# A change to a kernel

A Trainium2 kernel in raw Bass. Each change is traced through the code before it is run; then its result is given, and at the end why.

## The inputs

The reference program's inputs, by name, type and shape:

~~~text
L0_attn_z: float32 [4, 1024, 256]
L0_attn_ln_scale: float32 [256]
L0_attn_ln_bias: float32 [256]
L0_attn_w_qkv: float32 [256, 768]
L0_attn_w_proj: float32 [256, 256]
L0_attn_b_proj: float32 [256]
L0_ffn_index_b: int32 [512]
L0_ffn_index_t: int32 [512]
L0_ffn_sw1: float32 [128, 256]
L0_ffn_sb1: float32 [128]
L0_ffn_sw2: float32 [128, 256]
L0_ffn_sb2: float32 [128]
L0_ffn_sw3: float32 [256, 128]
L0_ffn_sb3: float32 [256]
L0_ffn_s_ln_g: float32 [128]
L0_ffn_s_ln_b: float32 [128]
L0_ffn_sg_w: float32 [1, 256]
L0_ffn_sg_b: float32 [1]
L0_ffn_eg_w: float32 [8, 256]
L0_ffn_eg_b: float32 [8]
L0_ffn_exp_bias: float32 [8]
L0_ffn_ew1: float32 [8, 128, 256]
L0_ffn_eb1: float32 [8, 128]
L0_ffn_ew2: float32 [8, 128, 256]
L0_ffn_eb2: float32 [8, 128]
L0_ffn_ew3: float32 [8, 256, 128]
L0_ffn_eb3: float32 [8, 256]
L0_ffn_sel_ln_g: float32 [128]
L0_ffn_sel_ln_b: float32 [128]
~~~

## The kernel

This version passes the check below. Parts that the changes do not touch are left out, as marked.

~~~python
import struct
from contextlib import ExitStack
import concourse.bass as bass
from concourse import mybir
P = 128
B, N, D = 4, 1024, 256
H, HD = 16, 16
E, F = 8, 128
M = 512
NT = N // P
KD = D // P
EPS = 1e-5
GH = 4
G = H // GH
HALF = 512
NH = N // HALF
HU = G * NH
QT = HALF // P
KR = 3 * HD
KM = KR + 2
VS = HD + 1
VW = 32
MT = M // P
PRODUCTS = [(0, 0), (1, 0), (0, 1), (2, 0), (1, 1), (0, 2)]
STACK = [(par, r // 3 * 4, 64 * par + r % 3 * HD, k, q) for r, (k, q) in enumerate(PRODUCTS) for par in range(2)]
ONES = struct.unpack("<f", struct.pack("<HH", 0x3F80, 0x3F80))[0]
SL = HU * NT
NS = B * SL
LEAD = 12
SLOTS = NS + LEAD + 3
# ... lines 31 to 45 left out
D_AT = (43, 51, 14, 19)
ROWS = 16 * (1 + GH)
def ring_order():
# ... lines 49 to 51 left out
        w, tau = divmod(t, SL)
# ... lines 53 to 68 left out
    last = B - 1
# ... lines 70 to 76 left out
RING = [item for t in range(-1, SLOTS + 1) for item in RING_AT[t]]
R_INDEX = {item: i for i, item in enumerate(RING)}
# ... lines 79 to 81 left out
    return key[0] in BY_ACT or key[0] in ADDED and key[1] < B - 1
# ... lines 83 to 97 left out
def build(nc, x, ln_params, w_q, w_k, w_v, w_proj, b_proj, index_b, index_t, sw12, sb12, sw3, sb3,
# ... lines 99 to 107 left out
    with ExitStack() as ctx:
        def sb(name, shape, dt=f32):
            return ctx.enter_context(nc.sbuf_tensor(name, shape, dt))
        def sem(name):
            return ctx.enter_context(nc.semaphore(name))
        x_sb = sb("x_sb", [P, NT, D])
        zn = sb("zn", [P, NT, D])
        zT = sb("zT", [P, KD, N])
        yT = sb("yT", [P, KD, N])
        x1 = sb("x1", [P, NT, D])
        hid = sb("hid", [P, NT, D])
        yA = sb("yA", [P, KD, N])
        sums = sb("sums", [P, NH, HALF])
        total = sb("total", [P, NH, GH * HALF // P])
        over = sb("over", [P, NH, GH * HALF // P])
        act = sb("act", [P, NT, F])
        qkf = sb("qkf", [P, N])
        resid = sb("resid", [P, N])
        parts = sb("parts", [P, 2, 3, N], bf16)
        qp = sb("qp", [P, NH, H, HALF], bf16)
        kp = sb("kp", [P, H, N], bf16)
        vaug = sb("vaug", [P, 2, NT, VS * H + VW - VS + 1])
        prob = sb("prob", [P, 2, GH, HALF])
        oT = sb("oT", [P, 2, HALF])
        wq = sb("wq", [P, KD, D])
        wk = sb("wk", [P, KD, D])
        wv = sb("wv", [P, KD, D])
        wp = sb("wp", [P, KD, D])
        w12 = sb("w12", [P, KD, 2 * F])
        w3 = sb("w3", [P, 1, D])
        wg = sb("wg", [P, KD, 1 + E])
# ... lines 139 to 145 left out
        lnp = sb("lnp", [P, 2, KD])
        hln = sb("hln", [P, 4])
        mhalf = sb("mhalf", [P, NT])
        ident = sb("ident", [P, P])
        iota = sb("iota", [P, E])
        iotai = sb("iotai", [P, E], i32)
        mx = sb("mx", [P, 2, GH * QT * 2])
        nm = sb("nm", [P, 2, GH * QT])
        mp = sb("mp", [GH * QT, 2, 2, P], bf16)
# ... lines 155 to 178 left out
        ohT = qkf[0:E, 0:M]
        ohTb = qkf[:, M:M + M // 2].bitcast(bf16)
        pickb = resid[:, HALF:N].bitcast(bf16).rearrange("p (e n) -> p e n", e=E)
        xg, xgn = (yA[:, i, :].rearrange("p (t d) -> p t d", d=D) for i in range(2))
        pick = qkf[0:E, :].rearrange("p (e n) -> p e n", e=E)
# ... lines 184 to 189 stand in the diff
        kflat = kp[:, :, :].rearrange("p h n -> p (h n)").bitcast(f32)
        we12 = kflat[:, 0:KD * E * 2 * F].rearrange("p (k e f) -> p k e f", k=KD, e=E)
        we3 = kflat[:, KD * E * 2 * F:KD * E * 2 * F + E * D].rearrange("p (e d) -> p e d", e=E)
        mout = resid[:, 0:D]
        fixed = resid[0:2, 0:HALF].bitcast(bf16)
# ... lines 195 to 200 stand in the diff
        s_fixed = sem("fixed_rows_filled")
        s_scale0 = sem("first_scale")
        s_zhalf = sem("first_half_normalized")
        s_k0 = sem("first_keys_stacked")
        s_q0 = sem("first_queries_stacked")
# ... lines 206 to 215 left out
        r_full = sem("ring_filled")
# ... lines 217 to 234 left out
        s_mrow = [sem("maxima_rows_even"), sem("maxima_rows_odd")]
        s_av = sem("value_product_step")
        s_oT = sem("output_evacuated")
        s_total = [sem("sums_spread_first_half"), sem("sums_spread_second_half")]
        s_over = [sem("reciprocals_stored_first_half"), sem("reciprocals_stored_second_half")]
# ... lines 240 to 245 stand in the diff
        s_hc = sem("hidden_chain")
        s_res = sem("result_ready")
        s_x1st = sem("x1_stored")
        s_out = sem("out_stored")
        s_idx = sem("index_steps")
# ... lines 251 to 270 left out
        def expert_bank(i):
            return sbuf2[1][:, i * HALF:(i + 1) * HALF].rearrange("p (t d) -> p t d", t=2)
        def routing(e):
            return sbuf2[0][:, e % 2 * HALF:(e % 2 + 1) * HALF]
# ... lines 275 to 280 left out
        const_loads = [
            (bproj[:, :], b_proj.partition_broadcast(P)),
            (wp[:, :, :], w_proj.rearrange("(k p) n -> p k n", p=P)),
# ... lines 284 to 296 left out
        PACK = [16 * len(STACK), 16 * len(STACK) * NH]
# ... lines 298 to 305 left out
        def _(sp):
            def load_x(b):
                sp.dma_start(x_sb[:, :, :], x_tiles[b, :, :, :]).then_inc(s_xin, 16)
            def pack_step(b, c, i):
                for n in range(3 * i, 3 * i + 3):
                    if n in (0, len(STACK)):
                        sp.wait_ge(s_third, 2 * KD * b + c + (n > 0) + 1)
                        if b > 0:
                            sp.wait_ge(s_av, SL * (b - 1) + (SL // 2 if c < 2 else SL))
                    par, plane, row, k, q = STACK[n if n < len(STACK) else (n - len(STACK)) // NH]
                    rows, h0, src = slice(row, row + HD), c // 2 * 8 + plane, slice(par * 64, par * 64 + 64)
                    if n < len(STACK):
                        sp.dma_start(kp[rows, h0:h0 + 4, :], parts[src, 0, k, :]).then_inc(s_pack[0], 16)
                    else:
                        qh = n % NH
                        sp.dma_start(qp[rows, qh, h0:h0 + 4, :],
                                     parts[src, 1, q, qh * HALF:(qh + 1) * HALF]).then_inc(s_pack[1], 16)
            def result_rows(u):
# ... lines 324 to 339 stand in the diff
                sp.wait_ge(s_recip, u + 1)
                sp.dma_start(over_dram[u, :].rearrange("(p n) -> p n", p=P), over[:, u % NH, :]).then_inc(s_over[u % NH], 16)
            def reciprocals_in(u):
                b, g, qh = u // HU, u % HU // NH, u % NH
                n = 4 * b + 2 * (g // 2) + qh
                row = GH * HD * (g % 2)
                sp.wait_ge(s_over[qh], 16 * (u // NH + 1))
                if g % 2 == 0 and n >= 2:
                    sp.wait_ge(s_div, n - 1)
                sp.dma_start(sums[row:row + GH * HD, qh, :],
                             over_dram[u, :].rearrange("(i o n) -> i o n", i=GH, o=1).to_broadcast([GH, HD, HALF]))\
                  .then_inc(s_rows[qh], 16)
            sp.dma_start(x_sb[:, 0:4, :], x_tiles[0, :, 0:4, :]).then_inc(s_xhalf, 16)
            sp.dma_start(x_sb[:, 4:8, :], x_tiles[0, :, 4:8, :]).then_inc(s_xin, 16)
            for dst, src in first_loads:
                sp.dma_start(dst, src).then_inc(s_first, 16)
            sp.wait_ge(s_src, 1)
            for par in range(2):
                for h in (0, 8):
                    first = plane_of(h, 1)
                    sp.dma_start(kp[64 * par + KR:64 * par + KM, first:first + 4, :],
                                 fixed[:, :].rearrange("p (o n) -> p o n", o=1).to_broadcast([2, 4, N]))                      .then_inc(s_fixed, 16)
            sp.dma_start(idx_in[:, 0, :], index_b.rearrange("(p c) -> p c", p=P)).then_inc(s_idxin, 16)
            sp.dma_start(idx_in[:, 1, :], index_t.rearrange("(p c) -> p c", p=P)).then_inc(s_idxin, 16)
            for dst, src in const_loads:
                sp.dma_start(dst, src).then_inc(s_const, 16)
            sp.wait_ge(s_part, 2)
            for part in range(2):
                if part == 1:
                    sp.wait_ge(s_second, 1)
                for par, plane, row, k, q in LARGEST:
                    if k == part:
                        sp.dma_start(kp[row:row + HD, plane:plane + 4, :], parts[par * 64:par * 64 + 64, 0, k, :])\
                          .then_inc(s_k0, 16)
            sp.wait_ge(s_part, 4)
            for part in range(2):
                if part == 1:
                    sp.wait_ge(s_second, 2)
                for par, plane, row, k, q in LARGEST:
                    if par == 1 and q == part:
                        sp.dma_start(qp[row:row + HD, 0, plane:plane + 4, :],
                                     parts[par * 64:par * 64 + 64, 1, q, 0:HALF]).then_inc(s_q0, 16)
            sp.wait_ge(s_third, 1)
            for par, plane, row, k, q in REST:
                sp.dma_start(kp[row:row + HD, plane:plane + 4, :], parts[par * 64:par * 64 + 64, 0, k, :])\
                  .then_inc(s_pack[0], 16)
            sp.wait_ge(s_third, 2)
            for par, plane, row, k, q in REST:
                sp.dma_start(qp[row:row + HD, 0, plane:plane + 4, :], parts[par * 64:par * 64 + 64, 1, q, 0:HALF])\
                  .then_inc(s_pack[1], 16)
            for par, plane, row, k, q in STACK:
                sp.dma_start(qp[row:row + HD, 1, plane:plane + 4, :], parts[par * 64:par * 64 + 64, 1, q, HALF:N])\
# ... lines 392 to 395 left out
            for t in range(SLOTS):
                w, tau = divmod(t, SL)
                if tau in MT_AT and 0 <= t // 8 - 1 < B * HU:
                    u = t // 8 - 1
                    g, qh = u % HU // NH, u % NH
                    sp.wait_ge(rv_free, TAKEN["mt", u][1] + 1)
                    first = plane_of(g * GH, 1)
                    for par in range(2):
                        for j in range(2):
                            row = 64 * par + KR + j
                            sp.dma_start(qp[row:row + 1, qh, first:first + 2, :],
                                         mp[GH // 2 * QT * par:GH // 2 * QT * (par + 1), u % 2, j, :])\
# ... lines 408 to 414 stand in the diff
                    if t == first + 4 and u < B * HU - 1:
                        reciprocals_in(u)
                if w < B and 12 <= tau < 24:
                    pack_step(w, 2, tau - 12)
                if w + 1 < B and 46 <= tau < 58:
# ... lines 420 to 426 left out
                if 1 <= w < B and tau == 32:
                    sp.wait_ge(s_x1, w)
                    sp.dma_start(x1_tiles[w - 1, :, :, :], x1[:, :, :]).then_inc(s_x1st, 16)
                if tau == 33 and w + 2 < B:
                    if w == 0:
                        sp.wait_ge(s_norm["z"], 2)
                    load_x(w + 2)
# ... lines 434 to 439 stand in the diff
                if w == B and tau == 11:
                    sp.wait_ge(s_res, B - 1)
                    sp.dma_start(out_tiles[B - 2, :, :, :], hid[:, :, :]).then_inc(s_out, 16)
            last = B - 1
            sp.wait_ge(s_av, NS)
            sp.dma_start(we12, ew12.rearrange("(k p) e f -> p k e f", p=P)).then_inc(s_we, 16)
            sp.dma_start(we3, ew3).then_inc(s_we, 16)
            for i in range(2):
                sp.wait_ge(s_x1, B + i)
                sp.dma_start(x1_tiles[last, :, 4 * i:4 * i + 4, :], x1[:, 4 * i:4 * i + 4, :]).then_inc(s_x1st, 16)
            sp.wait_ge(s_res, B)
            sp.dma_start(out_tiles[last, :, :, :], hid[:, :, :]).then_inc(s_out, 16)
# ... lines 452 to 455 left out
        def _(pool):
            nc.gpsimd.memset(mhalf[:, :], -0.5).then_inc(s_half, 1)
            nc.gpsimd.memset(ident[:, :], 0.0)
            nc.gpsimd.iota(iotai[:, :], pattern=[[1, E]], base=0, channel_multiplier=0).then_inc(s_iota, 1)
            pool.wait_ge(s_iota, 1)
            nc.gpsimd.affine_select(out=ident[:, :], in_=ident[:, :], compare_op=ALU.not_equal, fill=1.0,
# ... lines 462 to 465 left out
            nc.gpsimd.memset(vaug[:, :, :, 0:VS * H].rearrange("p a t (h c) -> p (a t) h c", c=VS)[:, :, :, HD:VS],
# ... lines 467 to 474 left out
            def rstd_of(k, n, t0, T, a):
                pool.wait_ge(s_mean[k], n + 1)
                step(nc.gpsimd.tensor_scalar(lv[k][:, t0:t0 + T], mv[k][:, t0:t0 + T, 1], 1.0, EPS, ALU.mult, ALU.add))
                nc.gpsimd.tensor_tensor(rstd[k][:, a, t0:t0 + T], lv[k][:, t0:t0 + T], mhalf[:, 0:T], ALU.pow)\
                    .then_inc(s_rstd[k], 1)
            def mean_of(k, n, a, width):
                half = st6[k == "z"]
                mean0, sq0, mean1, sq1 = half[:, :, 1], half[:, :, 2], half[:, :, 4], half[:, :, 5]
# ... lines 483 to 486 left out
                nc.gpsimd.tensor_scalar(neg[k][:, a, :], sum_m[:, :], -0.5, 0.0, ALU.mult, ALU.add)
                nc.gpsimd.tensor_scalar(sum_q[:, :], sum_q[:, :], 1.0 / width, 0.0, ALU.mult, ALU.add)
                step(nc.gpsimd.tensor_tensor(dif_q[:, :], dif_m[:, :], dif_m[:, :], ALU.mult))
                step(nc.gpsimd.tensor_scalar(dif_q[:, :], dif_q[:, :], 0.25, 0.0, ALU.mult, ALU.add))
                nc.gpsimd.tensor_tensor(mv[k][:, :, 1], sum_q[:, :], dif_q[:, :], ALU.add).then_inc(s_mean[k], 1)
            def neg_of(k, a):
                step(nc.gpsimd.tensor_scalar(neg[k][:, a, :], mv[k][:, :, 0], -1.0, 0.0, ALU.mult, ALU.add))
            def scaled(dst, src, k, a, scale, width):
                for t in range(NT):
                    ins = nc.gpsimd.tensor_scalar(dst[:, t, 0:width], src[:, t, 0:width], neg[k][:, a, t:t + 1],
                                                  scale[:, t:t + 1], ALU.add, ALU.mult)
                return ins
            def z_chain(b):
# ... lines 500 to 509 left out
                if b >= 3:
                    pool.wait_ge(r_full, R_INDEX["x", b - 3, 3] + 1)
                scaled(zn, x_sb, "z", a, r12, D).then_inc(s_norm["z"], 1)
            def z_with_bias(b):
# ... lines 514 to 518 left out
                scaled(x1, x_sb, "z", a, rstd["z"][:, a, :], D).then_inc(s_zs, 1)
                pool.wait_ge(s_zs, b + 1)
                nc.gpsimd.tensor_tensor(x1[:, :, :], x1[:, :, :],
                                        bproj[:, :].rearrange("p (o d) -> p o d", o=1).to_broadcast([P, NT, D]),
                                        ALU.add).then_inc(s_zb, 1)
            def add(kind, b, i):
# ... lines 525 to 527 left out
                t = slice(2 * i, 2 * i + 2)
                if kind == "p":
                    nc.gpsimd.tensor_tensor(x1[:, t, :], x1[:, t, :], zn[:, t, :], ALU.add).then_inc(s_added[kind], 1)
                else:
                    nc.gpsimd.tensor_tensor(hid[:, t, :], hid[:, t, :], {"h": b12, "w": b3}[kind][:, :]
                                            .rearrange("p (o d) -> p o d", o=1).to_broadcast([P, 2, D]),
                                            ALU.add).then_inc(s_added[kind], 1)
            def over_sums(b, kk, qh):
                u = HU * b + (2 * kk + 1) * NH + qh
                cols = slice(qh * HALF, (qh + 1) * HALF)
                pool.wait_ge(s_rows[qh], ROWS * (u // NH + 1))
                nc.gpsimd.tensor_tensor(yA[:, kk, cols], yA[:, kk, cols], sums[:, qh, :], ALU.mult).then_inc(s_div, 1)
            def residual(b, c):
                n = 2 * KD * b + c
# ... lines 542 to 545 left out
            def split(b, c):
                n = 2 * KD * b + c
                pool.wait_ge(s_resid, n + 1)
                nc.gpsimd.tensor_scalar(parts[:, c % 2, 1, :], resid[:, :], 1.0, 0.0, ALU.mult, ALU.add)\
# ... lines 550 to 559 left out
            step(nc.gpsimd.tensor_scalar(lv2[:, :], mv["z"][:, :, 1], 1.0 + EPS, EPS * EPS, ALU.mult, ALU.add))
# ... lines 561 to 566 left out
            for t in range(SLOTS):
                w, tau = divmod(t, SL)
                if tau == (4 if w == 0 else 3) and w < B:
                    residual(w, 2)
                    split(w, 2)
                if tau == (11 if w == 0 else 4) and w + 1 < B:
                    z_chain(w + 1)
# ... lines 574 to 579 stand in the diff
                    pool.wait_ge(s_rstd["f"], w - 1)
                    scaled(hid, hid, "f", 0, rstd["f"][:, 0, :], D).then_inc(s_norm["f"], 1)
                    pool.wait_ge(s_norm["f"], w - 1)
                    nc.gpsimd.tensor_tensor(hid[:, :, :], hid[:, :, :], x1[:, :, :], ALU.add).then_inc(s_res, 1)
                if 1 <= w <= B and tau == (15 if w < B else 2):
                    z_with_bias(w - 1)
                if tau in D_AT:
                    kk, qh = divmod(D_AT.index(tau), NH)
                    if 0 <= w - kk and w - kk < B and (w, qh) != (B, 1):
                        over_sums(w - kk, kk, qh)
# ... lines 590 to 592 left out
                if 1 <= w < B and tau == 25:
# ... lines 594 to 596 left out
                    scaled(x1, x1, "y", 0, rstd["y"][:, 0, :], D).then_inc(s_norm["y"], 1)
                    pool.wait_ge(s_norm["y"], w)
                    nc.gpsimd.tensor_tensor(x1[:, :, :], x1[:, :, :], x_sb[:, :, :], ALU.add).then_inc(s_x1, 1)
                if w + 1 < B and tau == 35:
                    split(w + 1, 0)
                if 1 <= w < B and tau == 36:
# ... lines 603 to 605 left out
                    if w + 1 < B:
                        pool.wait_ge(r_full, R_INDEX["z", w + 1, 3] + 1)
                    scaled(zn, x1, "x", 0, rstd["x"][:, 0, :], D).then_inc(s_norm["x"], 1)
# ... lines 609 to 621 left out
            pool.wait_ge(s_third, 2 * KD * B)
            nc.gpsimd.memset(resid[:, HALF:N], 0.0)
# ... lines 624 to 632 left out
            pool.wait_ge(r_full, R_INDEX["p", B - 1, 3] + 1)
# ... lines 634 to 658 left out
        def _(sc):
            def take_r(*key):
                sc.wait_ge(r_full, R_INDEX[key] + 1)
# ... lines 662 to 667 left out
            def ring_item(key):
                kind, b = key[0], key[1]
                if kind == "z":
                    i = key[2]
                    if i == 0 and b == 1:
                        sc.wait_ge(s_lead, 4)
                    elif i == 0 and b > 1:
                        sc.wait_ge(r_full, R_INDEX["qk", b - 1, 3, 1] + 1)
                    evac_T(zT, key, i, lnp[:, 0, i // NH:i // NH + 1], lnp[:, 1, i // NH:i // NH + 1])
                elif kind == "qk":
                    c, h = key[2], key[3]
                    n = 2 * KD * b + c
                    half = slice(h * HALF, (h + 1) * HALF)
                    i = NH * (c - 2) + h
                    if n >= 2 and b == 0:
                        sc.wait_ge(s_lead, i + 1)
# ... lines 684 to 686 left out
                    if h == 0 and n >= 1:
                        sc.wait_ge(s_resid, n)
                    if h == 0 and n >= 2:
                        sc.wait_ge(s_third, n - 1)
                        sc.wait_ge(s_pack[c % 2], packed(c % 2, n // 2))
                        if n == 2:
                            sc.wait_ge(s_k0, K0)
                        if n == 3:
                            sc.wait_ge(s_q0, Q0)
                    nc.scalar.activation(qkf[:, half], src[:, :], ACT.Copy).then_inc(taken, 1)
                    sc.wait_ge(taken, count)
                    nc.scalar.activation(parts[:, c % 2, 0, half], qkf[:, half], ACT.Copy).then_inc(s_part, 1)
                elif kind == "v":
                    i = key[2]
                    src = take_r(*key)
                    if i == 0 and b >= 2:
                        sc.wait_ge(s_av, SL * (b - 1))
                    if i == 0 and b == 0:
                        sc.wait_ge(s_vset, 1)
# ... lines 706 to 710 left out
                elif kind == "u":
                    evac_T(yT, key, key[2], hln[:, 0:1], hln[:, 1:2])
                elif kind in ADDED:
                    src = take_r(*key)
                    if kind == "p" and key[2] == 0:
                        sc.wait_ge(r_full, R_INDEX["z", min(b + 2, B - 1), 3] + 1)
                    elif kind == "h" and key[2] == 0 and b > 0:
                        sc.wait_ge(s_out, 16 * b)
                    elif kind == "w" and key[2] == 0:
                        sc.wait_ge(s_hc, 4 * b + 4)
                    dst = zn if kind == "p" else hid
                    nc.scalar.activation(dst[:, 2 * key[2]:2 * key[2] + 2, :].rearrange("p t d -> p (t d)"), src[:, :],
# ... lines 723 to 726 left out
            sc.wait_ge(s_half, 1)
            nc.scalar.activation(ex2[:, 0, :], mhalf[:, 0:2], ACT.Exp)
            sc.wait_ge(s_first, C_FIRST)
# ... lines 730 to 732 left out
            for part in range(2):
                if part == 0:
                    sc.wait_ge(s_part, 4)
                else:
                    sc.wait_ge(s_second, 2)
                for par, plane, row, k, q in LARGEST:
                    if par == 0 and q == part:
                        nc.scalar.dma_start(qp[row:row + HD, 0, plane:plane + 4, :],
                                            parts[par * 64:par * 64 + 64, 1, q, 0:HALF]).then_inc(s_q0, 16)
                for i in range(2 * part, 2 * part + 2):
                    ring_item(("v", 0, i))
            sc.wait_ge(s_const, C_ALL)
            for t in range(SLOTS):
# ... lines 746 to 750 left out
                if t in QK_LEAD:
                    i = QK_LEAD.index(t)
                    ring_item(("qk", 0, 2 + i // NH, i % NH))
                for a in range(2):
                    if 0 <= e < NS:
                        if e >= 2 and a == 0:
                            sc.wait_ge(s_av, e - 1)
                        sc.wait_ge(s_full, 2 * e + a + 1)
                        nc.scalar.activation(prob[:, e % 2, 2 * a:2 * a + 2, :].rearrange("p g n -> p (g n)"),
                                             sbuf2[a][:, :], ACT.Exp, scale=0.25).then_inc(s_free, 1)
                if e % 8 == 0 and 0 < e <= NS:
                    u = e // 8 - 1
                    sc.wait_ge(s_av, 8 * u + 8)
                    if u >= NH:
                        sc.wait_ge(s_rows[u % NH], ROWS * (u // NH))
                    nc.scalar.activation(oT[:, u % 2, :], obank[:, :], ACT.Copy).then_inc(s_oT, 1)
                if 1 <= w < B and tau in (46, 48):
                    i = int(tau == 48)
# ... lines 769 to 779 stand in the diff
            for kk in range(KD):
                sc.wait_ge(s_tfull, kk + 1)
                nc.scalar.activation(zT[:, kk, 0:M], sbuf2[0][:, kk * M:(kk + 1) * M], ACT.Identity)\
                    .then_inc(s_tfree, 1)
            sc.wait_ge(rv_free, TAKEN["gate",][1] + 1)
            nc.scalar.activation(gexp[:, :, :], gate[:, :, :], ACT.Tanh, scale=0.5).then_inc(s_ge, 1)
            sc.wait_ge(rv_free, TAKEN["oh",][1] + 1)
            nc.scalar.activation(ohT, ohTb[0:E, :], ACT.Copy).then_inc(s_oh, 1)
            sc.wait_ge(rv_free, TAKEN["h", last, 3][1] + 1)
            tanh(2 * last, 0, NT)
            sc.wait_ge(rv_free, TAKEN["mh", 1][1] + 1)
            sc.wait_ge(r_full, R_INDEX["x", last, 3] + 1)
            nc.scalar.activation(mact[:, 0:MT, :], mhid[:, :, 0:F], ACT.Tanh, scale=0.5).then_inc(s_he, 1)
            sc.wait_ge(s_g, 8)
            nc.scalar.activation(ex2[:, :, :], sc2[:, :, :], ACT.Exp).then_inc(s_ge, 1)
            for i in range(2):
                sc.wait_ge(s_mef, i + 1)
                nc.scalar.activation(mact[:, MT + 2 * i:MT + 2 * i + 2, :], expert_bank(i)[:, :, 0:F], ACT.Tanh, scale=0.5)\
                    .then_inc(s_he, 1)
            def evac_hidden(dst, key, width, g):
                src = take_r(*key)
                nc.scalar.activation(dst, src[:, 0:width], ACT.Identity, scale=hln[:, g:g + 1], bias=hln[:, g + 1:g + 2])\
                    .then_inc(ra_free, 1)
            evac_hidden(eT[:, 0:2 * P], ("te", 0), 2 * P, 2)
            evac_hidden(gT, ("tg",), M, 0)
            for i in range(2):
                ring_item(("u", last, i))
            evac_hidden(eT[:, 2 * P:4 * P], ("te", 1), 2 * P, 2)
        @block.tensor
        def _(pe):
            def open_r(*key):
                i = R_INDEX[key]
                if i >= 3:
                    by_act, n = TAKEN[RING[i - 3]]
                    pe.wait_ge(ra_free if by_act else rv_free, n + 1)
                return ring[i % 3]
            def open_s(i):
# ... lines 817 to 820 left out
                return sbuf2[i % 2]
            def transpose_in(key, src, kk, h):
                dst = open_r(*key)
                for t in range(4):
                    ins = nc.tensor.transpose(dst[:, t * P:(t + 1) * P], src[:, 4 * h + t, kk * P:(kk + 1) * P],
                                              ident[:, :])
                ins.then_inc(r_full, 1)
            def project(key, src, i, w, kd):
                dst = open_r(*key)
                for t in range(2 * i, 2 * i + 2):
                    for k in range(kd):
                        ins = nc.tensor.matmul(dst[:, (t - 2 * i) * D:(t - 2 * i + 1) * D], src[:, k, t * P:(t + 1) * P],
                                               w[:, k, :], start=(k == 0), stop=(k == kd - 1))
                ins.then_inc(r_full, 1)
            def keys_or_queries(dst, c, h):
                w, mt = (wk, wq)[c % 2], c // 2
                for k in range(KD):
                    ins = nc.tensor.matmul(dst[:, :], w[:, k, mt * P:(mt + 1) * P], zT[:, k, h * HALF:(h + 1) * HALF],
                                           start=(k == 0), stop=(k == KD - 1))
                return ins
            def ring_item(key):
                kind, b = key[0], key[1]
                if kind == "z":
# ... lines 844 to 847 left out
                    transpose_in(key, zn, key[2] // NH, key[2] % NH)
                elif kind == "qk":
# ... lines 850 to 854 left out
                    keys_or_queries(open_r(*key), c, h).then_inc(r_full, 1)
                elif kind == "v":
                    if key[2] == 0:
                        pe.wait_ge(ra_free, TAKEN["z", b, 3][1] + 1)
                    project(key, zT, key[2], wv, KD)
# ... lines 860 to 867 stand in the diff
                        pe.wait_ge(s_norm["x"], b + 1)
                    if key[2] == 1 and b == B - 1:
                        pe.wait_ge(s_norm["x"], B + 1)
                    transpose_in(key, zn, key[2] // NH, key[2] % NH)
                elif kind == "h":
# ... lines 873 to 876 left out
                    project(key, yT, key[2], w12, KD)
                elif kind == "u":
# ... lines 879 to 881 left out
                elif kind == "w":
# ... lines 883 to 890 left out
            for t in range(SLOTS):
                e = t - LEAD
                def max_products(js):
                    u = t // 8
                    g, qh = u % HU // NH, u % NH
# ... lines 896 to 903 left out
                    if t == SL // HU and js[0] == 0:
                        pe.wait_ge(s_pack[1], packed(1, 1))
                    for j in js:
                        h, qt, kh = max_item(t, j)
                        rows, h = slice(64 * (h % 2), 64 * (h % 2) + KR), plane_of(g * GH + h, 0)
                        dst = open_r("max", t, j)
                        nc.tensor.matmul(dst[:, :], qp[rows, qh, h, qt * P:(qt + 1) * P],
                                         kp[rows, h, kh * HALF:(kh + 1) * HALF],
                                         start=True, stop=True).then_inc(r_full, 1)
                def scores(a):
                    u, kt = e // 8, e % 8
                    g, qh = u % HU // NH, u % NH
                    dst = open_s(2 * e + a)
# ... lines 917 to 921 left out
                    for plane in range(2):
                        h = plane_of(g * GH + 2 * a, plane)
                        for j in range(2):
                            rows = slice(64 * j, 64 * j + (KM if plane else KR))
                            ins = nc.tensor.matmul(dst[:, j * HALF:(j + 1) * HALF], kp[rows, h, kt * P:(kt + 1) * P],
                                                   qp[rows, qh, h, :], start=plane == 0, stop=plane == 1)
                    ins.then_inc(s_full, 1)
                def value_product(v):
                    u, kt = v // 8, v % 8
                    b, g = u // HU, u % HU // NH
                    if kt == 0 and u > 0:
                        pe.wait_ge(s_oT, u)
# ... lines 934 to 936 left out
                    for i in range(GH):
                        c0 = (g * GH + i) * VS
                        ins = nc.tensor.matmul(obank[i * VW:(i + 1) * VW, :], vaug[:, b % 2, kt, c0:c0 + VW],
                                               prob[:, v % 2, i, :], start=(kt == 0), stop=(kt == NT - 1))
                    ins.then_inc(s_av, 1)
                def items():
                    for key in RING_AT[t]:
                        if key[0] == "mt":
                            u = key[1]
                            dst = open_r("mt", u)
                            pe.wait_ge(s_nm, u + 1)
                            nc.tensor.transpose(dst[0:GH * QT, 0:P], nm[:, u % 2, :], ident[:, :]).then_inc(r_full, 1)
                        elif key[0] != "max":
# ... lines 950 to 959 left out
                if t in QK_LEAD:
                    i = QK_LEAD.index(t)
                    keys_or_queries(sbuf2[i // 2][:, i % 2 * HALF:(i % 2 + 1) * HALF], 2 + i // NH, i % NH)\
                        .then_inc(s_lead, 1)
                if t < NS:
                    max_products(range(2, 4))
# ... lines 966 to 973 stand in the diff
            for kk in range(KD):
                for t in range(MT):
                    ins = nc.tensor.transpose(sbuf2[0][:, kk * M + t * P:kk * M + (t + 1) * P],
                                              xgn[:, t, kk * P:(kk + 1) * P], ident[:, :])
                ins.then_inc(s_tfull, 1)
            ring_item(("h", last, 3))
            pe.wait_ge(s_tfree, KD)
            dst = open_r("gate")
            for c in range(MT):
                for k in range(KD):
                    ins = nc.tensor.matmul(dst[:, c * 16:c * 16 + 1 + E], zT[:, k, c * P:(c + 1) * P], wg[:, k, :],
                                           start=(k == 0), stop=(k == KD - 1))
            ins.then_inc(r_full, 1)
            for i in range(MT // 2):
                project(("mh", i), zT, i, w12, KD)
            pe.wait_ge(s_g, 6)
            dst = open_r("oh")
            for c in range(MT):
                ins = nc.tensor.transpose(dst[0:E, c * P:(c + 1) * P], onehot[:, c, :], ident[:, :])
            ins.then_inc(r_full, 1)
# ... lines 994 to 999 left out
            def open_tiles(i, bias):
                for t in range(2):
                    m = slice((2 * i + t) * P, (2 * i + t + 1) * P)
                    nc.tensor.matmul(expert_bank(i)[:, t, :], ohT[:, m], bias[:, :], start=(t == 0), stop=False,
                                     skip_group_check=True)
            def add_tiles(i, lhs, w, stop):
                for t in range(2):
                    m = slice((2 * i + t) * P, (2 * i + t + 1) * P)
# ... lines 1008 to 1010 left out
            broadcast(0, 0, M)
            broadcast(1, 0, M)
            pe.wait_ge(s_oh, 1)
            for i in range(2):
                open_tiles(i, eb12)
                for e in range(E):
                    for k in range(KD):
                        if i == 0:
                            pe.wait_ge(s_xm, KD * e + k + 1)
                        ins = add_tiles(i, xm[:, k, e, :], we12[:, k, e, :], e == E - 1 and k == KD - 1)
                    if i == 0 and e + 2 < E:
                        broadcast(e + 2, 0, M)
                ins.then_inc(s_mef, 1)
            def hidden_T(key, t0, T):
                dst = open_r(*key)
                for t in range(T):
                    ins = nc.tensor.transpose(dst[:, t * P:(t + 1) * P], mact[:, t0 + t, :], ident[:, :])
                ins.then_inc(r_full, 1)
# ... lines 1029 to 1033 left out
            def routed_out(i):
                dst = open_r("mw", i)
# ... lines 1036 to 1038 left out
                ins.then_inc(r_full, 1)
# ... lines 1040 to 1057 left out
            for i in range(2):
                ring_item(("u", last, i))
# ... lines 1060 to 1062 left out
            for i in range(4):
                ring_item(("w", last, i))
# ... lines 1065 to 1067 left out
        def _(ve):
            def take_r(*key):
                ve.wait_ge(r_full, R_INDEX[key] + 1)
                return ring[R_INDEX[key] % 3]
# ... lines 1072 to 1083 left out
            def normalize(k, n, dst, src, t0, T, width):
                ve.wait_ge(s_rstd[k], n + 1)
                for t in range(t0, t0 + T):
                    ins = nc.vector.tensor_scalar(dst[:, t, 0:width], src[:, t, 0:width], mv[k][:, t, 0:1],
                                                  rstd[k][:, 0, t:t + 1], ALU.subtract, ALU.mult)
                ins.then_inc(s_norm[k], 1)
            def add_bias(key, t, dst, bias):
                src = take_r(*key)
                return nc.vector.tensor_tensor(dst[:, t:t + 2, :], src[:, :].rearrange("p (t d) -> p t d", t=2),
                                               bias[:, :].rearrange("p (o d) -> p o d", o=1)
                                               .to_broadcast([P, 2, D]), ALU.add).then_inc(rv_free, 1)
            def add_x1(b, i):
                src = take_r("p", b, i)
                if i == 0:
                    ve.wait_ge(s_zb, b + 1)
                nc.vector.tensor_tensor(x1[:, 2 * i:2 * i + 2, :], src[:, :].rearrange("p (t d) -> p t d", t=2),
                                        x1[:, 2 * i:2 * i + 2, :], ALU.add).then_inc(rv_free, 1)
            def gate_first(n, a, h1):
                ve.wait_ge(s_he, n + 1)
                nc.vector.scalar_tensor_tensor(a, a, 1.0, h1, ALU.add, ALU.mult).then_inc(s_hc, 1)
            def gate_second(n, a, h2):
                ve.wait_ge(s_hc, 2 * n + 1)
                nc.vector.scalar_tensor_tensor(a, a, 0.5, h2, ALU.mult, ALU.mult).then_inc(s_hc, 1)
# ... lines 1107 to 1110 left out
            def gated(n, t0, T):
                gate_product(n, act[:, t0:t0 + T, :], hid[:, t0:t0 + T, 0:F], hid[:, t0:t0 + T, F:2 * F])
            def reciprocals(u):
                qh = u % NH
                ve.wait_ge(s_total[qh], 16 * (u // NH + 1))
# ... lines 1116 to 1130 stand in the diff
                if n >= 1:
                    ve.wait_ge(s_third, n)
                nc.vector.tensor_tensor(resid[:, :], qkf[:, :], parts[:, c % 2, 0, :], ALU.subtract)\
                    .then_inc(s_resid, 1)
            def ring_item(key):
# ... lines 1136 to 1145 left out
                elif kind == "mt":
                    u = key[1]
                    src = take_r(*key)
                    nc.vector.tensor_copy(mp[:, u % 2, 0, :], src[0:GH * QT, 0:P]).then_inc(s_m1, 1)
                    ve.wait_ge(s_m1, u + 1)
                    nc.vector.tensor_tensor(mp[:, u % 2, 1, :], src[0:GH * QT, 0:P], mp[:, u % 2, 0, :],
# ... lines 1152 to 1165 left out
            for t in range(NT):
                ins = nc.vector.tensor_scalar(zn[:, t, :], x_sb[:, t, :], mv["z"][:, t, 0:1], r12[:, t:t + 1],
                                              ALU.subtract, ALU.mult)
# ... lines 1169 to 1174 left out
            nc.vector.tensor_scalar(idxn[:, 0, :], idxf[:, 0, :], 0.0, float(B), ALU.is_lt, ALU.mult)
            nc.vector.tensor_scalar(idxn[:, 1, :], idxf[:, 1, :], 0.0, float(N), ALU.is_lt, ALU.mult)\
# ... lines 1177 to 1180 left out
            nc.vector.tensor_scalar(idxn[:, 0, :], idxf[:, 0, :], float(N), None, ALU.mult).then_inc(s_idx, 1)
# ... lines 1182 to 1196 left out
            for t in range(SLOTS):
# ... lines 1198 to 1218 left out
                if 1 <= w < B:
                    for i in slots_of(tau, Y_STATS):
# ... lines 1221 to 1223 left out
                        ins = stats_of("y", x1, 2 * i, 2, D)
                        if i == 3:
                            ins.then_inc(s_stats["y"], 1)
                    for i in slots_of(tau, X_STATS):
                        ve.wait_ge(s_x1, w)
                        ins = stats_of("x", x1, 4 * i, 4, D)
                        if i == 1:
                            ins.then_inc(s_stats["x"], 1)
# ... lines 1232 to 1237 stand in the diff
                    n = int(tau == 49)
                    gate_first(2 * (w - 1) + n, act[:, 4 * n:4 * n + 4, :], hid[:, 4 * n:4 * n + 4, 0:F])
                    gate_second(2 * (w - 1) + n, act[:, 4 * n:4 * n + 4, :], hid[:, 4 * n:4 * n + 4, F:2 * F])
                if 1 <= w < B and tau == 49:
                    ve.wait_ge(s_mean["x"], w)
                    for i in range(2):
                        ve.wait_ge(s_hc, 4 * (w - 1) + 2 * i + 2)
                        ins = stats_of("u", act, 4 * i, 4, F)
                    ins.then_inc(s_stats["u"], 1)
                for key in RING_AT[t]:
                    if key[0] == "max" and (e >= 0 or key[2] >= 2):
                        ring_item(key)
# ... lines 1250 to 1263 stand in the diff
                    ins.then_inc(s_stats["y"], 1)
# ... lines 1265 to 1272 stand in the diff
                ve.wait_ge(s_x1, B + h)
                stats("x", x1, last + h, 4 * h, 4, D)
            for h in range(2):
                normalize("x", last + h, zn, x1, 4 * h, 4, D)
            ve.wait_ge(s_out, 16 * last)
            for i in range(2):
                add_bias(("h", last, i), 2 * i, hid, b12)
# ... lines 1280 to 1284 left out
            normalize("m", 0, xgn, xg, 0, MT, D)
            for i in range(2, 4):
                add_bias(("h", last, i), 2 * i, hid, b12)
            src = take_r("gate")
            nc.vector.tensor_tensor(gate[:, :, :], src[:, 0:16 * MT].rearrange("p (c n) -> p c n", n=16)[:, :, 0:1 + E],
                                    bgate[:, :].rearrange("p (o n) -> p o n", o=1).to_broadcast([P, MT, 1 + E]),
                                    ALU.add).then_inc(rv_free, 1)
            ve.wait_ge(s_ge, 1)
            nc.vector.tensor_scalar(gate[:, :, :], gexp[:, :, :], 0.5, 0.5, ALU.mult, ALU.add).then_inc(s_g, 2)
            ve.wait_ge(s_g, 2)
            nc.vector.tensor_tensor(gsel[:, :, :], gate[:, :, 1:1 + E],
                                    bexp[:, :].rearrange("p (o n) -> p o n", o=1).to_broadcast([P, MT, E]),
# ... lines 1297 to 1315 left out
            nc.vector.tensor_copy(ohTb[0:E, :], src[0:E, 0:M]).then_inc(rv_free, 1)
            for e in range(E):
                ve.wait_ge(s_bc, e + 1)
                for k in range(KD):
                    nc.vector.tensor_tensor(xm[:, k, e, :], zT[:, k, 0:M], routing(e), ALU.mult).then_inc(s_xm, 1)
            ve.wait_ge(s_g, 6)
            nc.vector.tensor_tensor(ohs[:, :, :], onehot[:, :, :], gate[:, :, 1:1 + E], ALU.mult).then_inc(s_g, 1)
# ... lines 1323 to 1325 left out
            gated(2 * last, 0, NT)
            stats("u", act, last, 0, NT, F)
            gate_product(2 * B - 1, mact[:, 0:MT, :], mhid[:, :, 0:F], mhid[:, :, F:2 * F])
            stats("g", mact, 0, 0, MT, F)
            normalize("u", last, act, act, 0, NT, F)
# ... lines 1331 to 1334 left out
            nc.vector.reciprocal(sum2[:, :], sum2[:, :]).then_inc(s_mix, 1)
            ve.wait_ge(s_mix, 3)
            nc.vector.tensor_tensor(wt2[:, :, :], ex2[:, :, :],
                                    sum2[:, :].rearrange("p (c o) -> p c o", o=1).to_broadcast([P, MT, 2]),
                                    ALU.mult).then_inc(s_mix, 1)
# ... lines 1340 to 1345 left out
            def masked_hidden(i, e):
# ... lines 1347 to 1350 left out
                nc.vector.tensor_tensor(zm[:, e, m], eT[:, m], routing(e)[:, 0:2 * P], ALU.mult).then_inc(s_zm, 1)
# ... lines 1352 to 1358 left out
            def routed_result(i):
                half = slice(2 * i, 2 * i + 2)
                normalize("o", i, mhid, mhid, 2 * i, 2, D)
                ve.wait_ge(s_norm["o"], i + 1)
                nc.vector.tensor_tensor(mhid[:, half, :], mhid[:, half, :], xg[:, half, :], ALU.add).then_inc(s_mres, 1)
# ... lines 1364 to 1371 left out
            for i in range(4):
                add_bias(("w", last, i), 2 * i, hid, b3)
                ve.wait_ge(rv_free, TAKEN["w", last, i][1] + 1)
# ... lines 1375 to 1389 left out
            nc.vector.tensor_tensor(hid[:, :, :], hid[:, :, :], x1[:, :, :], ALU.add).then_inc(s_res, 1)
# ... lines 1391 to 1433 left out
~~~

## The check

Each version is built for the chip and then run in the instruction-level simulator with its race detector on. The run must end, and the outputs must be finite and agree with the reference within bounds. A version can fail by a data race, a semaphore race, a deadlock, NaN or inf, wrong values, a read of memory that it has not written, or a refusal by the build. The simulator fills memory that was never written with NaN and refuses most reads of bytes that still belong to an earlier tile.

## Change 1, to the kernel above

~~~diff
--- before.py
+++ after.py
@@ -184,6 +184,7 @@
         mhid = x_sb[:, 0:MT, :]
         mact = zn[:, :, 0:F]
         gT, eT = zT[:, 0, M:2 * M], zT[:, 1, M:2 * M]
+        wx = zT[:, 0, M:M + D]
         xm = qp[:, :, :, :].rearrange("p a h n -> p (a h n)").bitcast(f32)\
             .rearrange("p (k e m) -> p k e m", k=KD, e=E)
         zm = vaug[:, :, :, :].rearrange("p a t c -> p (a t c)")[:, 0:E * M].rearrange("p (e m) -> p e m", e=E)
@@ -195,6 +196,7 @@
         sbuf2 = [ctx.enter_context(nc.psum_tensor(f"sc{i}", [P, 2 * HALF], f32)) for i in range(2)]
         ring = [ctx.enter_context(nc.psum_tensor(f"ring{i}", [P, HALF], f32)) for i in range(3)]
         obank = ctx.enter_context(nc.psum_tensor("obank", [P, HALF], f32))
+        by_token, by_row = sbuf2[0][:, 0:GH * GH], sbuf2[1][:, 0:HALF]
         s_xhalf = sem("first_half_of_x_loaded")
         s_half = sem("exponents_made")
         s_src = sem("fixed_rows_source_made")
@@ -240,6 +242,13 @@
         s_rows = [sem("result_rows_first_half"), sem("result_rows_second_half")]
         s_recip = sem("reciprocal_sums")
         s_div = sem("results_divided")
+        s_div64 = sem("last_half_group_divided")
+        s_wxz = sem("last_weights_cleared")
+        s_wx = sem("last_weights_loaded")
+        s_sum4 = sem("last_sums_by_token")
+        s_over4 = sem("last_reciprocals_by_token")
+        s_spread = sem("last_reciprocals_by_row")
+        s_odiv = sem("last_results_divided")
         s_clear = sem("weight_rows_cleared")
         s_x1 = sem("x1_ready")
         s_he = sem("hidden_tanh")
@@ -324,16 +333,12 @@
                 b, g, qh = u // HU, u % HU // NH, u % NH
                 row, cols = GH * HD * (g % 2), slice(qh * HALF, (qh + 1) * HALF)
                 sp.wait_ge(s_oT, u + 1)
-                if u < B * HU - 1:
-                    if u >= NH:
-                        sp.wait_ge(s_recip, u - 1)
-                    sp.dma_start(total[:, qh, :], oT[HD:P:VW, qh, :]).then_inc(s_total[qh], 16)
-                else:
-                    sp.dma_start(sums[row:row + GH * HD, qh, :], oT[HD:P:VW, qh, :].rearrange("p (o n) -> p o n", o=1)
-                                 .to_broadcast([GH, HD, HALF])).then_inc(s_rows[qh], 16)
+                if u >= NH:
+                    sp.wait_ge(s_recip, u - 1)
+                sp.dma_start(total[:, qh, :], oT[HD:P:VW, qh, :]).then_inc(s_total[qh], 16)
                 if u % HU == 0 and b > 0:
                     sp.wait_ge(r_full, R_INDEX["p", b - 1, 3] + 1)
-                for i in range(GH if u < B * HU - 1 else GH // 2):
+                for i in range(GH):
                     sp.dma_start(yA[row + i * HD:row + (i + 1) * HD, g // 2, cols],
                                  oT[i * VW:i * VW + HD, qh, :]).then_inc(s_rows[qh], 16)
             def reciprocals_out(u):
@@ -408,7 +413,7 @@
                               .then_inc(s_mrow[u % 2], 16)
                 for u in range(B * HU):
                     first = 8 * u + 8 + LEAD + (4 if u % HU == 0 else 1)
-                    if t == first:
+                    if t == first and u < B * HU - 1:
                         result_rows(u)
                     if t == first + 3 and u < B * HU - 1:
                         reciprocals_out(u)
@@ -434,6 +439,11 @@
                 if 2 <= w < B and tau == 24:
                     sp.wait_ge(s_res, w - 1)
                     sp.dma_start(out_tiles[w - 2, :, :, :], hid[:, :, :]).then_inc(s_out, 16)
+                if w == B - 1 and tau == 9:
+                    sp.wait_ge(s_wxz, 1)
+                    for i in range(GH):
+                        sp.dma_start(wx[i * VW:i * VW + HD, :], w_proj[D - GH * HD + i * HD:D - GH * HD + (i + 1) * HD, :])\
+                          .then_inc(s_wx, 16)
                 if w == B and tau == 0:
                     sp.wait_ge(s_x1, B - 1)
                     load_x(B - 1)
@@ -574,6 +584,9 @@
                 if tau == (6 if w == 0 else 5) and w < B:
                     residual(w, 3)
                     split(w, 3)
+                if w == B - 1 and tau == 5:
+                    pool.wait_ge(r_full, R_INDEX["qk", B - 1, 3, 1] + 1)
+                    nc.gpsimd.memset(wx, 0.0).then_inc(s_wxz, 1)
                 if 2 <= w <= B and tau == (6 if w < B else F_AT[1][1]):
                     mean_of("f", w - 2, 0, D)
                     rstd_of("f", w - 2, 0, NT, 0)
@@ -769,11 +782,6 @@
                     sc.wait_ge(s_added["h"], 4 * (w - 1) + 2 * i + 2)
                     tanh(2 * (w - 1) + i, 4 * i, 4)
             last = B - 1
-            u = B * HU - 1
-            sc.wait_ge(s_oT, u + 1)
-            for i in range(GH // 2, GH):
-                nc.scalar.dma_start(yA[GH * HD + i * HD:GH * HD + (i + 1) * HD, KD - 1, HALF:N],
-                                    oT[i * VW:i * VW + HD, u % 2, :]).then_inc(s_rows[1], 16)
             for key in RING_AT[SLOTS]:
                 if key[0] == "x":
                     ring_item(key)
@@ -860,8 +868,6 @@
                 elif kind == "p":
                     if key[2] % 2 == 0:
                         pe.wait_ge(s_div, 4 * b + 3 + key[2] // 2)
-                    elif key[2] == 3 and b == B - 1:
-                        pe.wait_ge(s_div, 4 * b + 5)
                     project(key, yA, key[2], wp, KD)
                 elif kind == "x":
                     if key[2] == 0:
@@ -966,8 +972,43 @@
                 if 0 <= e - 1 < NS:
                     value_product(e - 1)
             last = B - 1
+            row = GH * HD
+            def last_p(i, ts):
+                dst = open_r("p", last, i) if ts[0] == 0 else ring[R_INDEX["p", last, i] % 3]
+                for t in ts:
+                    out_t, m = dst[:, t * D:(t + 1) * D], slice((2 * i + t) * P, (2 * i + t + 1) * P)
+                    nc.tensor.matmul(out_t, yA[:, 0, m], wp[:, 0, :], start=True, stop=False)
+                    if i < 2:
+                        ins = nc.tensor.matmul(out_t, yA[:, 1, m], wp[:, 1, :], start=False, stop=True)
+                    else:
+                        m4 = slice((2 * i + t) * P - HALF, (2 * i + t + 1) * P - HALF)
+                        nc.tensor.matmul(out_t, yA[0:row, 1, m], wp[0:row, 1, :], start=False, stop=False)
+                        ins = nc.tensor.matmul(out_t, oT[:, 1, m4], wx, start=False, stop=True)
+                if ts[-1] == 1:
+                    ins.then_inc(r_full, 1)
+            pe.wait_ge(s_div, 4 * last + 3)
+            last_p(0, (0,))
+            pe.wait_ge(s_oT, B * HU)
+            for c in range(GH):
+                ins = nc.tensor.matmul(by_token[:, c * GH:(c + 1) * GH], oT[:, 1, c * P:(c + 1) * P], ident[:, HD:P:VW],
+                                       start=True, stop=True)
+            ins.then_inc(s_sum4, 1)
+            last_p(0, (1,))
+            for c in range(GH):
+                if c % 2 == 0:
+                    pe.wait_ge(s_over4, 2 + c // 2)
+                ins = nc.tensor.matmul(by_row[:, c * P:(c + 1) * P], sums[:, 1, c * P:(c + 1) * P], ident[:, :],
+                                       start=True, stop=True)
+                if c % 2 == 1:
+                    ins.then_inc(s_spread, 1)
+            last_p(1, (0, 1))
+            pe.wait_ge(s_div64, 1)
+            pe.wait_ge(s_wx, 16 * GH)
+            for i in range(2):
+                pe.wait_ge(s_odiv, i + 1)
+                last_p(2 + i, (0, 1))
             for key in RING_AT[SLOTS]:
-                if key[0] in ("p", "x") or key[0] == "h" and key[2] < 3:
+                if key[0] == "x" or key[0] == "h" and key[2] < 3:
                     ring_item(key)
             pe.wait_ge(s_norm["m"], 1)
             pe.wait_ge(s_free, 2 * NS)
@@ -1116,15 +1157,6 @@
                 if u >= NH:
                     ve.wait_ge(s_over[qh], 16 * (u // NH))
                 nc.vector.reciprocal(over[:, qh, :], total[:, qh, :]).then_inc(s_recip, 1)
-            def last_results(i):
-                n = HALF // 2
-                rows, cols = slice(P // 2, P), slice(i * n, (i + 1) * n)
-                if i == 0:
-                    ve.wait_ge(s_rows[1], ROWS * HU // NH * B)
-                nc.vector.reciprocal(sums[rows, 1, cols], sums[rows, 1, cols]).then_inc(s_recip, 1)
-                ve.wait_ge(s_recip, B * HU + i)
-                y = yA[:, KD - 1, HALF + i * n:HALF + (i + 1) * n]
-                nc.vector.tensor_tensor(y, y, sums[:, 1, cols], ALU.mult).then_inc(s_div, 1)
             def residual(b, c):
                 n = 2 * KD * b + c
                 ve.wait_ge(s_part, 2 * n + 2)
@@ -1232,6 +1264,10 @@
                 for u in range(B * HU - 1):
                     if t == 8 * u + 8 + LEAD + (6 if u % HU == 0 else 3):
                         reciprocals(u)
+                if t == SLOTS - 5:
+                    ve.wait_ge(s_rows[1], ROWS * (B * HU // NH - 1))
+                    half = yA[0:GH * HD, KD - 1, HALF:N]
+                    nc.vector.tensor_tensor(half, half, sums[0:GH * HD, 1, :], ALU.mult).then_inc(s_div64, 1)
                 if w + 1 < B and tau == 35:
                     residual(w + 1, 0)
                 if 1 <= w < B and tau in (47, 49):
@@ -1250,14 +1286,23 @@
             last = B - 1
             ve.wait_ge(s_wide, 1)
             nc.vector.tensor_copy(pickb[0:E, :, :], pick).then_inc(s_pickb, 1)
+            ve.wait_ge(s_sum4, 1)
+            ve.wait_ge(s_over[1], 16 * (B * HU // NH - 1))
+            nc.vector.reciprocal(over[:, 1, :], by_token).then_inc(s_over4, 1)
+            ve.wait_ge(s_over4, 1)
+            for h in range(2):
+                nc.vector.tensor_copy(sums[:, 1, h * HALF // 2:(h + 1) * HALF // 2].rearrange("p (n r) -> p n r", r=VW),
+                                      over[:, 1, 2 * h * GH:2 * (h + 1) * GH].rearrange("p (n o) -> p n o", o=1)
+                                      .to_broadcast([P, 2 * GH, VW])).then_inc(s_over4, 1)
+            add_x1(last, 0)
+            for h in range(2):
+                ve.wait_ge(s_spread, h + 1)
+                cols = slice(h * HALF // 2, (h + 1) * HALF // 2)
+                nc.vector.tensor_tensor(oT[:, 1, cols], oT[:, 1, cols], by_row[:, cols], ALU.mult).then_inc(s_odiv, 1)
             for i in range(4):
                 h = i // 2
-                if i == 1:
-                    last_results(0)
-                    last_results(1)
-                if i == 3:
-                    normalize("y", last, x1, x1, 0, 4, D)
-                add_x1(last, i)
+                if i > 0:
+                    add_x1(last, i)
                 ve.wait_ge(rv_free, TAKEN["p", last, i][1] + 1)
                 ins = stats_of("y", x1, 2 * i, 2, D)
                 if i % 2 == 1:
@@ -1265,8 +1310,7 @@
                     mean_of("y", last + h, 4 * h, 4)
             for h in range(2):
                 half = slice(4 * h, 4 * h + 4)
-                if h == 1:
-                    normalize("y", B, x1, x1, 4, 4, D)
+                normalize("y", last + h, x1, x1, 4 * h, 4, D)
                 ve.wait_ge(s_norm["y"], B + h)
                 nc.vector.tensor_tensor(x1[:, half, :], x1[:, half, :], x_sb[:, half, :], ALU.add).then_inc(s_x1, 1)
             for h in range(2):
~~~

### Trace

1. The hunks, in order.
- Adds `wx = zT[:, 0, M:M + D]`, an alias of zT columns 512 to 767, shape [128, 256].
- Adds `by_token` (sbuf2[0], 16 columns) and `by_row` (sbuf2[1], columns 0 to 511).
- Adds seven semaphores.
- `result_rows` loses its branches for u = 31 and is no longer called for u = 31.
- SP at w=3, tau=9 loads 4 row groups of `w_proj` into wx (`s_wx`).
- Pool at w=3, tau=5 clears wx (`s_wxz`).
- ACT loses two tail DMAs into yA and a wait on `s_oT`.
- PE loses the wait `s_div >= 17`, gains `last_p`, and gains the by_token and by_row matmuls.
- DVE loses `last_results`, gains a multiply at t = SLOTS-5 (`s_div64`), and gains a new tail with reordered `normalize`.

Constants: HU=8, SL=64, NS=256, SLOTS=271, ROWS=80. The last u is 31, with g=3 and qh=1.

2. Is wx free when Pool clears it? The memset waits `r_full >= R_INDEX["qk",3,3,1]+1`. The readers of zT before that memset are the qk matmuls and the v projections. The passing ACT code overwrites zT for batch b after `R_INDEX["qk", b-1, 3, 1] + 1`, which marks that item as the last zT reader of a batch. No "z" item follows for b=4. `ring_order` is left out, so the place of "v" 3 is not shown directly. SP waits `s_wxz >= 1` before its DMAs, and PE waits `s_wx >= 64` for 4 DMAs of 16 each, the full count. Pool at tau 5 has just run `residual(w,3)` and `split(w,3)`, which already depend on that qk item, so no cycle arises.

3. Later users of these bytes. `gT = zT[:,0,512:1024]` overlaps wx. It is written by `evac_hidden(gT, ("tg",)…)` after `take_r("tg")`, a PE ring item later than `last_p(3)`. The Trainium skill, "PSUM — Partial Sum Buffer", states that matmuls start and complete in program order, so that increment covers the wx reads. The ACT writes to `zT[:, kk, 0:M]` touch other columns.

4. The semaphore `s_div`. D_AT gives kk0qh0 at tau 43, kk0qh1 at 51, kk1qh0 at 14 and kk1qh1 at 19 (the last two for batch w-1). At w=4, tau reaches 14 (t=270), so `over_sums(3,1,0)` runs and (4, qh 1) is excluded. Pool's total is 15, and `last_p(0)` waits 4·3+3 = 15. DVE no longer adds increments 16 and 17. The wait for 17 is removed, and the `4b+4 = 16` wait sat in `ring_item("p")`, which the tail no longer calls for "p". No printed wait exceeds 15.

5. The multiply at t=266 (w=4, tau=10). It waits `s_rows[1] >= 80·15 = 1200`. The odd u from 1 to 29 number 15, each giving 4 yA DMAs plus `reciprocals_in`, 80 in all. So 1200 is now the final total. For u=29 (g=2, row 0), yA[0:64,1,512:1024] and sums[0:64,1] are written, matching the operands. ACT's wait for u=31 is `80·(31//2) = 1200`, which is reachable. Both SBUF inputs start at partition 0. Pool's `over_sums(3,1,0)` uses columns 0 to 511 and sums[:,0], which are disjoint. No remaining instruction reads yA[64:128,1,512:], since `last_p` for i≥2 reads only `yA[0:row,1,m]`.

6. Is sbuf2[0] free for by_token? PE waits `s_oT >= 32`. ACT's copy for u=31 sits at e=256, after its last Exp at e=255 in queue order, and it waits `s_av >= 256`. The value product for v=255 read prob, which needs those Exps complete (the wait lines 934 to 936 are left out). Both score buffers are therefore read out. The same wait covers `oT[:,1]`.

7. The values of by_token. out[token, j] = Σp oT[p, c·128+token]·ident[p, 16+32j], the sum row of head j. `ident[:, 16:128:32]` has 4 columns and is fp32 like oT. The four groups share a bank, each with start and stop set. The Trainium skill, "PSUM — Partial Sum Buffer", says a start clears bits and not data, so single-matmul groups keep their values. Rows 17 to 31 of each oT group come from the following vaug columns. obank is written on all 128 partitions and copied whole. For the last head c0 = 255, so columns reach 286 of a width of 288. The vaug fill at lines 466 to 474 is partly left out. The passing code already streams those columns through the value product, but here they are multiplied by zero, so they must be finite. An unwritten pad would already have been read by the passing matmul.

8. The DVE tail.
- The reciprocal into `over[:,1,:]` waits `s_sum4` and `s_over[1] >= 240`, which is 15 stores and the full count.
- The copies wait `s_over4 >= 1`. They write sums[token,1, c·128 + j·32 + r] = over[token, c·4+j], which is 8×32 = 256 columns per h.
- Earlier accesses to sums[:,1]: the DMA write is covered by the 1200 wait. Pool's `over_sums(3,0,1)` read is the 14th `s_div` increment, and PE waited 15 before `s_sum4`.
- DVE's own read at t=266 is ordered by the wait `s_over4 >= 1` before the copies. The reciprocal it waits for follows that read on a strict FIFO queue, so its increment covers the read.

9. The by_row matmuls. out[a,n] = sums[n,1,c·128+a], so row a = 32j+r holds the reciprocal of head j for token n. This matches the oT layout. The waits are 2 for c=0,1 and 3 for c=2,3, matching the copies. wx rows 32i to 32i+15 hold `w_proj` rows 192+16i, which are heads 12 to 15 and equal wp[64:128,1]. The other rows are zero. m4 for i=2, t=0 is 0:128, and for i=3, t=1 it is 384:512. The arithmetic holds.

10. Is by_row safe as a bank? All 512 fp32 columns are one 2 KiB bank, bank 0 of sbuf2[1]. `s_spread` rises to 1 after c=1. DVE at h=0 waits `s_spread >= 1` and reads `by_row[:, 0:256]` on all 128 partitions. PE meanwhile runs c=2 and c=3, writing columns 256 to 511 of the same bank, and waits only `s_over4 >= 3`, which DVE raised before that read. PE does not wait `s_odiv` until after c=3. So nothing orders DVE's h=0 read against the c=2,3 writes. `add_x1(last, 0)` before it waits on r_full for p0, which is raised before the by_row matmuls, so it adds no order. The Trainium skill, "PSUM — Partial Sum Buffer", states that a TensorE write and a VectorE read on one bank and quadrant collide even on disjoint columns, and says to guard by bank. The missing order holds on every schedule, while actual overlap in time depends on timing.

11. Remaining places.
- `last_p(0,(0,))` and `last_p(0,(1,))` use the same ring bank, and t=0's group is closed before t=1 starts.
- `last_p(1)` to `last_p(3)` open their slots through `open_r`.
- DVE runs both oT multiplies before `add_x1(1)`, and PE raises `s_spread` to 2 without needing them, so no cycle forms.
- The oT multiply has one PSUM input.
- The later transposes into sbuf2[0] follow `s_over4`.
- The counts of `normalize("y", last+h)` are unchanged.

12. Weighing. Counts, values and liveness close on the printed lines. The one open fault is step 10, the DVE read of by_row's first half, unordered with the PE writes to its second half in the same bank. The forecast is a PSUM bank conflict reported as a data race. A pass remains possible if only overlapping bytes or actual time overlap are flagged.

Verdict before the run: it fails with a data race (chance of passing: 42 in 100).

### Result

The version failed with a data race.

~~~text
PsumBankConflict: PSUM bank conflict (core 0): DVE READ(sc1) and the earlier PE WRITE(sc1) both use PSUM bank 2, partitions 0-31, and nothing orders them: the earlier instruction is PE instruction #4524 and engine DVE is only synchronized with PE instructions through #4522.
Prior Instruction I-10153 :  PE Matmult out=[dt.float32@sc1_set+384:[[1024, 128], [1, 128]]] in=[dt.float32@ident_set:[[128, 128], [1, 128]], dt.float32@sums_set+896:[[1024, 128], [1, 128]]] start_tensor_calc=True stop_tensor_calc=True tile_size=(128, 128) tile_position=(0, 0)  update:S[last_reciprocals_by_row]++1
Current Instruction I-13083 : DVE TensorTensor wait:S[last_reciprocals_by_row]>=1 out=[dt.float32@oT_set+512:[[1024, 128], [1, 256]]] in=[dt.float32@oT_set+512:[[1024, 128], [1, 256]], dt.float32@sc1_set:[[1024, 128], [1, 256]]] op=AluOpType.mult  update:S[last_results_divided]++1
~~~

## Trying a fix

Step 10 found this fault. DVE instruction I-13083 reads columns 0 to 255 after `s_spread` reaches 1, PE #4522. PE #4524, c=3, writes from column 384 of bank 2. A repair can separate the halves by bank; `sbuf2[1]` has a second, idle bank, which keeps the halves overlapping.

~~~diff
--- before.py
+++ after.py
@@ -197,5 +197,6 @@
         ring = [ctx.enter_context(nc.psum_tensor(f"ring{i}", [P, HALF], f32)) for i in range(3)]
         obank = ctx.enter_context(nc.psum_tensor("obank", [P, HALF], f32))
-        by_token, by_row = sbuf2[0][:, 0:GH * GH], sbuf2[1][:, 0:HALF]
+        by_token = sbuf2[0][:, 0:GH * GH]
+        by_row = sbuf2[1][:, :].rearrange("p (h n) -> p h n", h=2)
         s_xhalf = sem("first_half_of_x_loaded")
         s_half = sem("exponents_made")
@@ -998,5 +999,5 @@
                 if c % 2 == 0:
                     pe.wait_ge(s_over4, 2 + c // 2)
-                ins = nc.tensor.matmul(by_row[:, c * P:(c + 1) * P], sums[:, 1, c * P:(c + 1) * P], ident[:, :],
+                ins = nc.tensor.matmul(by_row[:, c // 2, c % 2 * P:(c % 2 + 1) * P], sums[:, 1, c * P:(c + 1) * P], ident[:, :],
                                        start=True, stop=True)
                 if c % 2 == 1:
@@ -1299,5 +1300,5 @@
                 ve.wait_ge(s_spread, h + 1)
                 cols = slice(h * HALF // 2, (h + 1) * HALF // 2)
-                nc.vector.tensor_tensor(oT[:, 1, cols], oT[:, 1, cols], by_row[:, cols], ALU.mult).then_inc(s_odiv, 1)
+                nc.vector.tensor_tensor(oT[:, 1, cols], oT[:, 1, cols], by_row[:, h, 0:HALF // 2], ALU.mult).then_inc(s_odiv, 1)
             for i in range(4):
                 h = i // 2
~~~

The products for c=2 and c=3 now land in bank 3, while the first DVE multiply reads bank 2; the second waits for `s_spread` at 2. Both banks are free, since the `s_oT` wait follows the last Exp, and `s_odiv` orders later PE writes. No count or space total changes. The remaining risk is a later fault the first one hid, in the `wx` reuse or the reordered tail, which the printed lines do not suggest. Chance of passing: 79 in 100.

The patched version passed the check.

The run confirms that moving columns 256 to 511 of `by_row` to a second bank removes the conflict and that no later fault was hidden in `wx` or the reordered tail; the patched version was not run on a chip. The patch cures the fault. It gives up no part of the change: DVE's first multiply may still overlap the products for c=2 and c=3. No other printed place needs the same mending.

## Why change 1 failed

The deciding rule comes from the Trainium skill, "PSUM — Partial Sum Buffer": a TensorE write and a VectorE read on one bank and quadrant collide even on disjoint columns.

Before the change these lines had no such hazard. `last_results` took the reciprocals and multiplied with `yA` and `sums`, all in SBUF, so no PSUM bank was shared there.

A chip would be harmed whenever the two accesses overlap in time, with a `PSUM_COLLISION` error and wrong read data (not run).

The trace in hindsight. The forecast before the first run was right, and for the real cause. Step 10 decided it, and it holds. The result settles step 12's doubt: disjoint columns of one bank are flagged when nothing orders them.

Step 5 is too wide in "No remaining instruction reads yA[64:128,1,512:]": `xgn` is a view of `yA[:, 1, :]`, and PE transposes it after `normalize("m", 0, xgn, xg, 0, MT, D)` rewrites it. What holds is that `last_p` does not read the old values there, so the slip changes nothing.

Steps 2, 6 and 7 rested on left-out lines (`ring_order`, the value-product waits, the vaug fill). In step 8 DVE's write after a read is ordered by the wait `s_over4 >= 1`. The patched version keeps those lines and passes, which settles them for the simulator only.

To carry over. When a change lets an engine read part of a PSUM region while PE still writes another part, convert both column ranges to 2 KiB banks. Every PE write to that bank and quadrant must be ordered against the read, not only the writes to its own columns. The same holds for any two of TensorE, ScalarE and VectorE on one bank and quadrant, for reads and writes alike.
